# A change to a kernel

A Trainium2 kernel in raw Bass. Each change is traced through the code before it is run; then its result is given, and at the end why.

## The inputs

The reference program's inputs, by name, type and shape:

~~~text
L0_attn_x: float32 [32, 256, 128]
L0_attn_Wkqv: float32 [16, 128, 264]
L0_attn_bkqv: float32 [16, 264]
L0_attn_Wp: float32 [128, 128]
L0_attn_bp: float32 [128]
L0_ffn_gate_w: float32 [16, 128]
L0_ffn_e_bias: float32 [16]
L0_ffn_gate_proj: float32 [16, 64, 128]
L0_ffn_up_proj: float32 [16, 64, 128]
L0_ffn_down_proj: float32 [16, 128, 64]
L0_ffn_shared_gate_w: float32 [64, 128]
L0_ffn_shared_up_w: float32 [64, 128]
L0_ffn_shared_down_w: float32 [128, 64]
L1_attn_wq: float32 [128, 128]
L1_attn_wk: float32 [128, 128]
L1_attn_wv: float32 [128, 128]
L1_attn_wo: float32 [128, 128]
L1_ffn_w1: float32 [128, 512]
L1_ffn_b1: float32 [512]
L1_ffn_w2: float32 [512, 128]
L1_ffn_b2: float32 [128]
~~~

## The kernel

This version passes the check below. Parts that the changes do not touch are left out, as marked.

~~~python
from contextlib import ExitStack
import concourse.bass as bass
from concourse import mybir
ALU = mybir.AluOpType
ACT = mybir.ActivationFunctionType
F32 = mybir.dt.float32
BF16 = mybir.dt.bfloat16
F32R = mybir.dt.float32r
AX_X = mybir.AxisListType.X
P = 128
H = 16
DH = P // H
N = 256
TB = N // P
VW = DH + 1
LN_EPS = 1e-5
E = 16
# ... lines 18 to 26 left out
TC = CHUNK // P
WIDTH = 512
WB = WIDTH // P
# ... lines 30 to 33 left out
R_BP, R_EB, R_B2, R_WIDTH = 0, P, P + E, 2 * P + E
# ... lines 35 to 46 left out
    def sb(self, name, shape, dt=F32):
        return self.stack.enter_context(self.nc.sbuf_tensor(name, shape, dt))
# ... lines 49 to 52 left out
def load_and_fold(nc, io, keep, tiles):
    with ExitStack() as stack:
# ... lines 55 to 60 left out
        ones_row = m.sb("ones_row", [1, P])
# ... lines 62 to 77 left out
        x_in = [m.sem(f"x_in{half}") for half in range(2)]
# ... lines 79 to 107 left out
        job(DVE_COPY, P, R_WIDTH, [(slice(0, R_WIDTH), ones_row[:, :], bias_row[:, :])], keep.biases[:, :])
# ... lines 109 to 124 left out
        with nc.Block() as block:
            @block.sync
            def _(sp):
# ... lines 128 to 132 left out
                for dst, src in (
# ... lines 134 to 138 left out
                    (bias_row[:, R_B2:R_B2 + P], row("L1_ffn_b2")),
# ... lines 140 to 165 left out
            def _(pool):
                nc.gpsimd.memset(eps[:, :], LN_EPS).then_inc(eps_set, 1)
                nc.gpsimd.memset(ones_row[:, :], 1.0).then_inc(ones_set, 1)
                for g in range(H // 4):
                    flat = lambda part: part[:, 4 * g:4 * g + 4, :].rearrange("p a b -> p (a b)")
                    pool.wait_ge(read_by_act, by_act(turned + g))
                    nc.gpsimd.tensor_scalar(flat(keep.fold_hi), exact[:, g % 2, :], 1.0, 0.0, ALU.mult, ALU.add
# ... lines 173 to 177 left out
            def _(pe):
                pe.wait_ge(ident_in, 16)
                pe.wait_ge(consts_in, 16)
                for n, (kind, parts, cols, items, dst) in enumerate(jobs):
# ... lines 182 to 205 left out
                    for at, (c, lhsT, rhs) in enumerate(items):
                        if rhs is None:
# ... lines 208 to 303 left out
def causal_attention(nc, keep, batches):
    pairs = batches // 2
    PT = 2 * TB
# ... lines 307 to 315 left out
    with ExitStack() as stack:
# ... lines 317 to 407 left out
        def pe_values(pe, p, u, i):
# ... lines 409 to 416 left out
            for q in range(GH):
                nc.tensor.matmul(o_ps[q * ROWS:(q + 1) * ROWS, a * N:(a + 1) * N], v[:, i, a * TB, g * GH + q, :],
                                 pT[:, u % 2, q, 0:2, :], start=True, stop=False, skip_group_check=True)
            for q in range(GH):
                last = nc.tensor.matmul(o_ps[q * ROWS:(q + 1) * ROWS, a * N + P:(a + 1) * N],
                                        v[:, i, a * TB + 1, g * GH + q, :], pT[:, u % 2, q, 2, :], start=False,
                                        stop=True, skip_group_check=True)
# ... lines 424 to 471 left out
        def pool_round(hi, exact):
            nc.gpsimd.tensor_tensor(hi[:, 0:4], exact[:, 0:4], ones[:, :], ALU.mult)
            return nc.gpsimd.tensor_scalar(hi[:, 4:W2], exact[:, 4:W2], 1.0, 0.0, ALU.mult, ALU.add)
# ... lines 475 to 481 left out
        def pool_add_bias(pool, p):
            pool.wait_ge(xh_done, (p + 1) * PT)
            xs = keep.x[:, bass.ds(p * PT, PT), :]
            nc.gpsimd.tensor_tensor(xs, xs, keep.biases[:, R_BP:R_BP + P].unsqueeze(1).to_broadcast([P, PT, P]),
                                    ALU.add).then_inc(bp_added, 1)
# ... lines 487 to 501 left out
        def dve_max(dve, p, s):
# ... lines 503 to 508 left out
            for q in range(heads):
                scores = s_ps[kind][:, q * width:(q + 1) * width]
                last = nc.vector.tensor_tensor_reduce(out=scores, in0=scores, in1=keep.mask[:, N - width:N], scale=-1.0,
                                                      scalar=3.4e38, op0=ALU.add, op1=ALU.min,
# ... lines 513 to 528 left out
        def dve_normalise(dve, p, t):
# ... lines 530 to 534 left out
            nc.vector.tensor_tensor(attn[:, t, :].rearrange("p (h e) -> p h e", h=H), by_head[:, :, 0:DH],
                                    rec[:, t, :].unsqueeze(2).to_broadcast([P, H, DH]), ALU.mult
                                    ).then_inc(attn_done, 1)
        def dve_residual(dve, p):
            dve.wait_ge(proj_ready, p + 1)
            dve.wait_ge(bp_added, p + 1)
            xs = keep.x[:, bass.ds(p * PT, PT), :]
            nc.vector.tensor_tensor(xs, misc[:, :].rearrange("p (t d) -> p t d", t=PT), xs, ALU.add
# ... lines 543 to 562 left out
        END = pairs - 1
# ... lines 564 to 710 left out
def moe(nc, keep, tiles):
# ... lines 712 to 729 left out
    with ExitStack() as stack:
# ... lines 731 to 805 left out
        def pe_down(pe, n):
# ... lines 807 to 812 left out
            for t in range(TC):
                last = nc.tensor.matmul(y_ps[:, t * P:(t + 1) * P], inter[0:rows, q, t * P:(t + 1) * P],
                                        keep.downT[0:rows, j, :], start=(j == 0 and t == 0),
                                        stop=(j == BLOCKS - 1), skip_group_check=True)
# ... lines 817 to 853 left out
        def dve_route(dve, r, part):
# ... lines 855 to 860 left out
            def group_ranks(d):
# ... lines 862 to 864 left out
                then(v.tensor_tensor(grank[:, :, hi], grank[:, :, hi], gtest[:, :, lo], ALU.add))
# ... lines 866 to 868 left out
            if part == 0:
# ... lines 870 to 873 left out
                bias = keep.biases[:, R_EB:R_EB + E].unsqueeze(1).to_broadcast([P, T2, E])
                then(v.tensor_tensor(choice[:, :, :], score[:, :, :], bias, ALU.add))
                half = choice[:, :, :].rearrange("p t (q a) -> p (t q) a", a=2)
                hi2f = hi2[:, :, :, :].rearrange("p t g h -> p (t g h)")
                sum2f = sum2[:, :, :, :].rearrange("p t g h -> p (t g h)")
                v.tensor_tensor(hi2f, half[:, :, 0], half[:, :, 1], ALU.max)
                then(v.tensor_tensor(sum2f, half[:, :, 0], half[:, :, 1], ALU.add))
                hi2p = hi2[:, :, :, :].rearrange("p t g h -> p (t g) h")
                sum2p = sum2[:, :, :, :].rearrange("p t g h -> p (t g) h")
                v.tensor_tensor(gs, hi2p[:, :, 0], hi2p[:, :, 1], ALU.add)
                then(v.tensor_tensor(gt, sum2p[:, :, 0], sum2p[:, :, 1], ALU.max))
                then(v.tensor_tensor(gs, gs, gt, ALU.max))
                then(v.tensor_copy(grank[:, :, :], level[:, :].unsqueeze(1).to_broadcast([P, T2, NG])))
            elif part < NG:
                group_ranks(part)
            elif part == 4:
                then(v.tensor_scalar(gtest[:, :, :], grank[:, :, :], float(TOPK_GROUP), None, ALU.is_lt))
                grouped = choice[:, :, :].rearrange("p t (g a) -> p (t g) a", g=NG)
                then(v.tensor_tensor(grouped, grouped, gt.unsqueeze(2).to_broadcast([P, T2 * NG, EG]), ALU.mult))
# ... lines 893 to 895 left out
            elif part == 5:
                fourth = top[:, :, TOP_K - 1:TOP_K].to_broadcast([P, T2, E])
                v.tensor_tensor(above[:, :, :], choice[:, :, :], fourth, ALU.is_gt)
                then(v.tensor_tensor(tied[:, :, :], choice[:, :, :], fourth, ALU.is_equal))
            elif part == 6:
                v.tensor_reduce(total[:, :], above[:, :, :], AX_X, ALU.add)
                then(v.tensor_tensor_scan(out=nth[:, :], data0=run[:, :], data1=tied[:, :, :].rearrange("p t e -> p (t e)"),
                                          initial=0.0, op0=ALU.mult, op1=ALU.add))
                then(v.tensor_tensor(nths, nths, total[:, :].unsqueeze(2).to_broadcast([P, T2, E]), ALU.add))
                then(v.scalar_tensor_tensor(out=tied[:, :, :], in0=nths, scalar=float(TOP_K),
                                            in1=tied[:, :, :], op0=ALU.is_le, op1=ALU.mult))
            elif part == 7:
                then(v.tensor_tensor(above[:, :, :], above[:, :, :], tied[:, :, :], ALU.add))
                then(v.tensor_tensor(test[:, :, :], above[:, :, :], score[:, :, :], ALU.mult))
                then(v.tensor_reduce(total[:, :], test[:, :, :], AX_X, ALU.add))
            else:
                then(v.tensor_scalar(total[:, :], total[:, :], 1e-20, None, ALU.add))
                then(v.reciprocal(inv[:, :], total[:, :]))
                after(dve, w_turned, r)
                for i in range(2):
                    at = slice(i * TC, (i + 1) * TC)
                    last = v.scalar_tensor_tensor(out=weight[:, :, i, :], in0=test[:, at, :], scalar=SCALING,
                                                  in1=inv[:, at].unsqueeze(2).to_broadcast([P, TC, E]),
# ... lines 919 to 921 left out
        def dve_ahead(dve):
            for t in range(TC):
                n = TC + t
                nc.vector.tensor_scalar(xh[:, 1, t, :], keep.x[:, n, :], keep.rstd_col(n), keep.shift_col(n),
                                        ALU.mult, ALU.add).then_inc(ahead_done, 1)
            dve.wait_ge(xh_turned, 2)
            nc.vector.tensor_copy(xTs[:, 1, :], y_ps[:, :]).then_inc(ahead_done, 1)
        def dve_residual(dve, c):
            dve.wait_ge(down_done, (c + 1) * BLOCKS)
            xs = keep.x[:, c * TC:(c + 1) * TC, :]
            nc.vector.tensor_tensor(xs, y_ps[:, :].rearrange("p (t d) -> p t d", t=TC), xs, ALU.add).then_inc(res_done, 1)
# ... lines 933 to 940 left out
        with nc.Block() as block:
# ... lines 942 to 1040 left out
            def _(dve):
# ... lines 1042 to 1045 left out
                for n in range(LAST):
# ... lines 1047 to 1055 left out
                            dve.wait_ge(w_in[c % 2][j // PIECE], 32 * (c // 2 + 1))
                        dve.wait_ge(gated_done, product + 1)
                        after(dve, down_done, n - RING + 1)
                        nc.vector.tensor_tensor(inter[:, q, :], gated[:, j % 2, :], w_all[:, c % 2, j, :],
                                                ALU.mult).then_inc(inter_done, 1)
                    else:
                        dve.wait_ge(down_done, n - RING + 1)
                        nc.vector.tensor_tensor(inter[0:INTER, q, :], g_ps[q][INTER:P, :], act_g[INTER:P, q, :],
                                                ALU.mult).then_inc(inter_done, 1)
                    if j == 0 and c > 0:
                        dve_residual(dve, c - 1)
                    if j == 3 and c > 0:
                        dve_stats(dve, c - 1)
                    if j == 4 and c > 0:
                        dve_aggregate(dve, c - 1)
                    for of_pair, part in route_at.get(n, ()):
                        dve_route(dve, of_pair, part)
                dve_residual(dve, chunks - 1)
                dve_stats(dve, chunks - 1)
                dve_aggregate(dve, chunks - 1)
def hyperbolic_attention_and_mlp(nc, io, keep, y_dram, batches):
    GROUP = 4
    GROUPS = H // GROUP
    HP = H // 2
    PITCH = 64
    DROWS = 3 * DH + 4
    IROW, IROWS = 32, 6
    NORM_Q, NORM_K = 3 * DH, 3 * DH + 2
    W2 = 2 * N
# ... lines 1085 to 1096 stand in the diff
    with ExitStack() as stack:
        m = Names(nc, stack)
        xh = m.sb("xh3", [P, TB, P])
        xTs = m.sb("xTs3", [P, 2, N])
        sq = m.sb("sq", [P, TB, 2 * P])
        sides = m.sb("sides", [P, TB, 2, H])
        signs = m.sb("signs", [P, 2, TB, 2, H])
        rows = m.sb("rows", [P, 2, TB, H, PITCH], F32R)
        rowsT = m.sb("rowsT", [P, RING, 2, N], F32R)
        u = m.sb("u", [P, RING, 2 * W2])
        spare = m.sb("spare", [P, HP, 2 * W2])
        v = m.sb("v3", [P, TURN, TB, H, ROWS])
        o = m.sb("o3", [P, TURN, GROUPS, N])
        rec = m.sb("rec3", [P, TB, H])
        attn = m.sb("attn3", [P, TB, P])
        attnT = m.sb("attnT3", [P, N])
        part_stats = m.sb("part_stats3", [P, TURN, TB, 6])
        part_mv = m.sb("part_mv3", [P, TURN, TB, 2])
        eps = m.sb("eps4", [P, 1])
        std4 = m.sb("std4", [P, TURN, TB])
        rstd4 = m.sb("rstd4", [P, TURN, TB])
        xh4 = m.sb("xh4", [P, TURN, TB, P])
        hidden = m.sb("hidden", [P, WB, N])
        w1_rows = m.sb("w1_rows", [P, WIDTH])
        w1 = m.sb("w1", [P, WIDTH])
        w2 = m.sb("w2", [P, WB, P])
# ... lines 1123 to 1129 stand in the diff
        r_ps = [m.ps(f"r_ps{n}", [P, 512]) for n in range(2)]
        misc = m.ps("misc3", [P, 512])
        spread = lambda at, n, form, **by: r_ps[1][:, at:at + n].rearrange(form, **by)
        norm2 = spread(0, 64, "p (j s h) -> p j s h", s=2, h=H)
        gap = spread(64, 64, "p (j s h) -> p j s h", s=2, h=H)
        whole = spread(128, 64, "p (j s h) -> p j s h", s=2, h=H)
        inverse = spread(256, 128, "p (a j s h) -> p a j s h", a=2, s=2, h=H)
        far = spread(384, 64, "p (a j h) -> p a j h", a=2, h=H)
        S_ = m.sem
        zeroed, v_cleared, stats_done = S_("zeroed"), S_("v_cleared"), S_("stats_done3")
        var_done = S_("var_done3")
        xh_done, xh_turned, xT_done, qkv_ready = S_("xh_done3"), S_("xh_turned3"), S_("xT_done3"), S_("qkv_ready")
        hi_done, qkv_taken = S_("hi_done"), S_("qkv_taken")
        norm2_done, gap_done = S_("norm2_done"), S_("gap_done")
        sides_done, inverse_done, masked_done, far_done = S_("sides_done"), S_("inverse_done"), S_("masked_done"), S_("far_done")
        inv_hi_done, rows_done, rows_turned, rowsT_done = S_("inv_hi_done"), S_("rows_done"), S_("rows_turned"), [S_(f"rowsT_done{n}") for n in range(2)]
        pair_ready, dist_done, u_done = S_("pair_ready"), S_("dist_done"), S_("u_done")
        raised = S_("raised")
        prod_done, root_done, ln_done, w_done, pv_done = S_("prod_done"), S_("root_done"), S_("ln_done"), S_("w_done"), S_("pv_done3")
        sum_landed = [S_(f"sum_landed{n}") for n in range(HP // 2)]
        o_copied, o_turned, rec_done, attn_done = S_("o_copied3"), S_("o_turned3"), S_("rec_done3"), S_("attn_done3")
        attn_turned, attnT_done, proj_ready, res_done = S_("attn_turned3"), S_("attnT_done3"), S_("proj_ready3"), S_("res_done3")
# ... lines 1152 to 1157 stand in the diff
        def slot(i, p):
            return (i * HP + p) % RING
        def next_pair(b, p, one_after):
            if p + 1 < HP:
                return b, p + 1
            return (b + 1, 0) if one_after else None
        def pe_turn_x(pe, b):
            pe.wait_ge(xh_done, (b + 1) * TB)
            after(pe, res_done, b - 3)
            after(pe, hi_done, b * TB)
            after(pe, qkv_taken, b * TB)
            for j in range(TB):
                last = nc.tensor.transpose(misc[:, j * P:(j + 1) * P], xh[:, j, :], keep.ident)
            last.then_inc(xh_turned, 1)
        def pe_qkv(pe, b, j):
            pe.wait_ge(xT_done, b + 1)
            after(pe, hi_done, b * TB + j)
            after(pe, qkv_taken, b * TB + j)
            nc.tensor.matmul(misc[:, 0:3 * P], xTs[:, 0, j * P:(j + 1) * P], keep.qkvoT[:, 0:3, :], start=True,
                             stop=True).then_inc(qkv_ready, 1)
        def pe_turn_rows(pe, b, p):
            if p == 0:
                pe.wait_ge(rows_done, b + 1)
                after(pe, relu_done, 2 * (b - 4) - 1)
            after(pe, rowsT_done[p % 2], b * (HP // 2) + p // 2)
            for side in range(2):
                for j in range(TB):
                    at = (side * TB + j) * P
                    src = rows[:, side, j, 2 * p:2 * p + 2, :].rearrange("p h f -> p (h f)").bitcast(F32)
                    last = nc.tensor.transpose(r_ps[p % 2][:, at:at + P], src, keep.ident)
            last.then_inc(rows_turned, 1)
        def pe_pairs(pe, b, p, i):
            pe.wait_ge(rowsT_done[p % 2], b * (HP // 2) + p // 2 + 1)
            after(pe, dist_done, b * HP + p)
            after(pe, u_done, b * HP + p)
# ... lines 1193 to 1201 left out
        def pe_values(pe, b, g, i):
            pe.wait_ge(w_done, b * HP + 2 * g + 2)
# ... lines 1204 to 1209 left out
            for j in range(TB):
                for q in range(GROUP):
                    out = o_ps[q * ROWS:(q + 1) * ROWS, (g % 2) * N:(g % 2 + 1) * N]
                    at = q % 2 * W2 + j * N
                    last = nc.tensor.matmul(out, v[:, i, j, g * GROUP + q, :],
                                            u[:, slot(i, 2 * g + q // 2), at:at + N],
                                            start=(j == 0), stop=(j == TB - 1), skip_group_check=True)
# ... lines 1217 to 1234 left out
                                        keep.qkvoT[:, 3, :], start=True, stop=True)
            last.then_inc(proj_ready, 1)
        def pe_keep_busy(count):
            for n in range(count):
                nc.tensor.matmul(o_ps[:, N:2 * N], keep.ident, keep.qkvoT[:, 0:2, :], start=True, stop=True,
                                 skip_group_check=True)
        def pe_fold_w1(pe):
            pe.wait_ge(weights_in, 16 * 5)
            nc.tensor.matmul(o_ps[:, :], zsum[:, :], w1_rows[:, :], start=True, stop=False)
            nc.tensor.matmul(o_ps[:, :], last_row[:, :], b1_row[:, :], start=False, stop=True).then_inc(w1_ready, 1)
        def pe_turn_x4(pe, b, i, to, into):
            pe.wait_ge(xh4_done, (b + 1) * TB)
            for j in range(TB):
                last = nc.tensor.transpose(to[:, into + j * P:into + (j + 1) * P], xh4[:, i, j, :], keep.ident)
            last.then_inc(x4_turned, 1)
        def pe_hidden(pe, b, half, rows_read):
            if half == 0:
                pe.wait_ge(w1_folded, 1)
            pe.wait_ge(rowsT_done[half], rows_read)
            after(pe, relu_done, 2 * b - 1 + half)
            for n in range(HW):
                w = half * HW + n
                last = nc.tensor.matmul(r_ps[half][:, n * N:(n + 1) * N], w1[:, w * P:(w + 1) * P], xTs[:, 1, :], start=True,
                                        stop=True)
            last.then_inc(h_ready, 1)
        def pe_y(pe, b, copies):
            pe.wait_ge(o_copied, copies)
            pe.wait_ge(relu_done, 2 * (b + 1))
            after(pe, y_done, b)
# ... lines 1264 to 1273 stand in the diff
            for j in range(TB):
                t = b * TB + j
                nc.scalar.activation(xh[:, j, :], keep.x[:, t, :], ACT.Identity, bias=keep.shift_col(t),
                                     scale=keep.rstd_col(t)).then_inc(xh_done, 1)
        def act_xT(act, b):
            act.wait_ge(xh_turned, b + 1)
            after(act, qkv_ready, b * TB)
            nc.scalar.copy(xTs[:, 0, :], misc[:, 0:N]).then_inc(xT_done, 1)
        def act_both_xT(act, b, b4):
            act.wait_ge(xh_turned, b + 1)
            act.wait_ge(x4_turned, b4 + 1)
            after(act, qkv_ready, b * TB)
            after(act, h_ready, 2 * b4)
            nc.scalar.copy(xTs[:, :, :].rearrange("p s n -> p (s n)"), misc[:, :]).then_inc(xT_done, 1)
        def act_hi(act, b, j):
            act.wait_ge(qkv_ready, b * TB + j + 1)
            after(act, rows_turned, b * HP)
            after(act, norm2_done, b)
            by_head = lambda n: misc[:, n * P:(n + 1) * P].rearrange("p (h e) -> p h e", h=H)
            twice = lambda n: by_head(n).unsqueeze(2).to_broadcast([P, H, 2, DH])
            first = rows[:, 0, j, :, 0:2 * DH].rearrange("p h (n e) -> p h n e", n=2)
            apart = rows[:, 1, j, :, 0:4 * DH].rearrange("p h (n e) -> p h n e", n=2)[:, :, :, 0:DH]
            nc.scalar.activation(first, twice(0), ACT.Copy, scale=-4.0)
            nc.scalar.activation(apart, twice(1), ACT.Copy)
            nc.scalar.activation(sq[:, j, :], misc[:, 0:2 * P], ACT.Square).then_inc(hi_done, 1)
        def copy_rows(engine, b, p, i):
            engine.wait_ge(rows_turned, b * HP + p + 1)
            after(engine, pair_ready, b * HP + p - RING + 1)
            dst = rowsT[:, slot(i, p), :, :].rearrange("p s n -> p (s n)")
            src = r_ps[p % 2][:, :]
            ins = nc.scalar.copy(dst, src) if engine is nc.scalar else nc.vector.tensor_copy(dst, src)
            ins.then_inc(rowsT_done[p % 2], 1)
        def act_roots(act, b, p, i):
# ... lines 1307 to 1310 left out
            else:
                act.wait_ge(u_done, b * HP + p + 1)
# ... lines 1313 to 1316 left out
        def act_weights(act, b, p, i, logarithm):
            pair = u[:, slot(i, p), :]
            whole = p in PRODUCTS
            if logarithm:
                wait_sum(act, b, p)
                nc.scalar.activation(pair, pair, ACT.Ln, bias=1.0 if whole else 0.0).then_inc(ln_done, 1)
            else:
                act.wait_ge(ln_done, b * HP + p + 1)
                nc.scalar.activation(pair, pair, ACT.Exp, scale=-1.0 if whole else -2.0).then_inc(w_done, 1)
# ... lines 1326 to 1337 left out
            act.wait_ge(x4_turned, b + 1)
            after(act, h_ready, 2 * b)
            nc.scalar.copy(xTs[:, 1, :], at).then_inc(late_xT4_done, 1)
        def act_relu(act, b, half):
            act.wait_ge(h_ready, 2 * b + half + 1)
            after(act, y_ready, b)
            dst = hidden[:, half * HW:(half + 1) * HW, :].rearrange("p w n -> p (w n)")
            nc.scalar.activation(dst, r_ps[half][:, :], ACT.Relu).then_inc(relu_done, 1)
        def pool_sum(pool, b, p, i):
            pool.wait_ge(root_done, b * HP + p + 2)
            at = slot(i, p)
            nc.gpsimd.dma_start(u[:, at:at + 2, :], spare[:, p:p + 2, :], accum_op=ALU.add).then_inc(sum_landed[p // 2], 16)
        def pool_product(pool, b, p, i):
            pool.wait_ge(u_done, b * HP + p + 1)
            wait_sum(pool, b - 1, p)
            n = b * len(PRODUCTS) + PRODUCTS.index(p)
            pair, extra = u[:, slot(i, p), :], spare[:, p, :]
            nc.gpsimd.tensor_scalar(extra, pair, 1.0, 2.0, ALU.mult, ALU.add).then_inc(raised, 1)
            pool.wait_ge(raised, n + 1)
            nc.gpsimd.tensor_tensor(extra, extra, pair, ALU.mult).then_inc(prod_done, 1)
        def pool_norm(pool, b):
            pool.wait_ge(xh_turned, b)
            for j in range(TB):
                t = b * TB + j
                nc.gpsimd.tensor_scalar(xh[:, j, :], keep.x[:, t, :], keep.rstd_col(t), keep.shift_col(t),
                                        ALU.mult, ALU.add).then_inc(xh_done, 1)
        def pool_norm4(pool, b, i):
            pool.wait_ge(rstd4_done, b + 1)
            after(pool, x4_turned, b - TURN + 1)
# ... lines 1367 to 1372 stand in the diff
            after(dve, pv_done, (b - TURN + 1) * GROUPS)
            by_head = lambda n: misc[:, n * P:(n + 1) * P].rearrange("p (h e) -> p h e", h=H)
            vec.scalar_tensor_tensor(out=rows[:, 0, j, :, 2 * DH:3 * DH], in0=by_head(0), scalar=-4.0,
                                     in1=rows[:, 0, j, :, 0:DH], op0=ALU.mult, op1=ALU.subtract)
            vec.tensor_tensor(rows[:, 1, j, :, DH:2 * DH], by_head(1), rows[:, 1, j, :, 0:DH], ALU.subtract)
            vec.tensor_copy(v[:, i, j, :, 0:DH], by_head(2)).then_inc(qkv_taken, 1)
        def dve_features(dve, b):
            vec = nc.vector
            vec.tensor_reduce(r_ps[1][:, 0:64],
                              sq[:, :, :].rearrange("p j (g e) -> p (j g) e", e=DH), AX_X, ALU.add).then_inc(norm2_done, 1)
            dve.wait_ge(norm2_done, b + 1)
            vec.tensor_scalar(gap, norm2, -1.0, 1.0, ALU.mult, ALU.add).then_inc(gap_done, 1)
            vec.tensor_scalar(rows[:, 0, :, :, NORM_Q], norm2[:, :, 0, :], 2.0, None, ALU.mult)
            vec.tensor_scalar(rows[:, 1, :, :, NORM_K], norm2[:, :, 1, :], 2.0, None, ALU.mult).then_inc(gap_done, 1)
            dve.wait_ge(gap_done, 2 * b + 1)
            vec.tensor_scalar(sides[:, :, :, :], gap, -1.0, TINY, ALU.mult, ALU.max).then_inc(sides_done, 1)
            vec.tensor_scalar(signs[:, 0], gap, 0.0, None, ALU.is_ge)
            vec.tensor_scalar(signs[:, 1], gap, 0.0, None, ALU.is_lt).then_inc(sides_done, 1)
            dve.wait_ge(sides_done, 3 * b + 1)
            vec.tensor_tensor(sides[:, :, :, :], gap, sides[:, :, :, :], ALU.max).then_inc(sides_done, 1)
            dve.wait_ge(gap_done, 2 * b + 2)
            for side, at in ((0, NORM_Q), (1, NORM_K)):
                vec.scalar_tensor_tensor(out=rows[:, side, :, :, at + 1], in0=norm2[:, :, side, :], scalar=2.0,
                                         in1=rows[:, side, :, :, at], op0=ALU.mult, op1=ALU.subtract)
            dve.wait_ge(sides_done, 3 * (b + 1))
            vec.reciprocal(whole, sides[:, :, :, :]).then_inc(inverse_done, 1)
        def dve_features_end(dve, b):
            vec = nc.vector
            dve.wait_ge(inverse_done, b + 1)
            vec.tensor_tensor(inverse, whole.unsqueeze(1).to_broadcast([P, 2, TB, 2, H]), signs[:, :, :, :, :], ALU.mult
                              ).then_inc(masked_done, 1)
            dve.wait_ge(masked_done, b + 1)
            for a in range(2):
                ins = vec.scalar_tensor_tensor(out=far[:, a, :, :], in0=signs[:, 1 - a, :, 1, :], scalar=BIG,
                                               in1=inverse[:, a, :, 1, :], op0=ALU.mult, op1=ALU.add)
# ... lines 1408 to 1419 left out
        def dve_distances(dve, b, p, i):
            dve.wait_ge(pair_ready, b * HP + p + 1)
            after(dve, pv_done, b * GROUPS + p // 2 - RING // 2 + 1)
            nc.vector.tensor_scalar(u[:, slot(i, p), :], d_ps[:, :], 0.0, None, ALU.max).then_inc(dist_done, 1)
        def dve_ratio(dve, b, p, i):
            dve.wait_ge(dist_done, b * HP + p + 1)
            nc.vector.scalar_tensor_tensor(out=u[:, slot(i, p), :], in0=i_ps[:, :], scalar=1.0 / DEN_MIN,
                                           in1=u[:, slot(i, p), :], op0=ALU.min, op1=ALU.mult).then_inc(u_done, 1)
        def dve_copy_o(dve, b, n, i):
            dve.wait_ge(pv_done, b * GROUPS + 2 * n + 2)
            after(dve, o_turned, (b - TURN + 1) * TB)
            nc.vector.tensor_copy(o[:, i, 2 * n:2 * n + 2, :], o_ps[:, :].rearrange("p (g n) -> p g n", g=2)
                                  ).then_inc(o_copied, 1)
        def dve_normalise(dve, b, j):
            dve.wait_ge(o_turned, b * TB + j + 1)
            ov = misc[:, :].rearrange("p (h r) -> p h r", h=H)
            nc.vector.reciprocal(rec[:, j, :], ov[:, :, DH]).then_inc(rec_done, 1)
            dve.wait_ge(rec_done, b * TB + j + 1)
            after(dve, attn_turned, b)
            nc.vector.tensor_tensor(attn[:, j, :].rearrange("p (h e) -> p h e", h=H), ov[:, :, 0:DH],
                                    rec[:, j, :].unsqueeze(2).to_broadcast([P, H, DH]), ALU.mult
                                    ).then_inc(attn_done, 1)
        def dve_residual(dve, b):
            dve.wait_ge(proj_ready, b + 1)
            xs = keep.x[:, bass.ds(b * TB, TB), :]
            nc.vector.tensor_tensor(xs, misc[:, N:2 * N].rearrange("p (t d) -> p t d", t=TB), xs, ALU.add
                                    ).then_inc(res_done, 1)
        def dve_stats(b, i):
            for j in range(TB):
                nc.vector.bn_stats(part_stats[:, i, j, :], keep.x[:, b * TB + j, :]).then_inc(stats_done, 1)
        def dve_aggregate(b, i):
            for j in range(TB):
                nc.vector.bn_aggr(part_mv[:, i, j, :], part_stats[:, i, j, :]).then_inc(var_done, 1)
        def dve_rstd4(dve, b, i):
# ... lines 1454 to 1459 stand in the diff
                                    ).then_inc(y_done, 1)
        def over_batches(engine, body):
            def turn(r, some):
                for i in range(some):
                    b = TURN * r + i
                    known = isinstance(b, int)
                    before = lambda n: not known or b >= n
                    behind = lambda n: not known or b + n < batches
                    body(b, i, before(1), before(2), before(3), before(4), before(5), behind(1), behind(2))
            whole = batches // TURN
            for r in range(2):
                turn(r, TURN)
            with engine.Fori(2, whole) as r:
                turn(r, TURN)
            turn(whole, batches % TURN)
        def written_out(body):
            for b in range(batches):
                body(b, b % TURN, b >= 1, b >= 2, b >= 3, b >= 4, b >= 5, b + 1 < batches, b + 2 < batches)
        END = batches - 1
        with nc.Block() as block:
            @block.tensor
            def _(pe):
                pe_turn_x(pe, 0)
                for j in range(TB):
                    pe_qkv(pe, 0, j)
                for p in range(EARLY_ROWS):
                    pe_turn_rows(pe, 0, p)
                pe_pairs(pe, 0, 0, 0)
                pe_fold_w1(pe)
                def body(b, i, one_before, two_before, three_before, four_before, five_before, one_after, two_after):
                    for p in range(HP):
                        following = next_pair(b, p, one_after)
                        if following:
                            pe_pairs(pe, *following, i if p + 1 < HP else (i + 1) % TURN)
                        if one_after and p == 0:
                            pe_turn_x(pe, b + 1)
                        if four_before and p == 0:
                            if not one_after:
                                pe.wait_ge(res_done, b - 2)
                            pe_turn_x4(pe, b - 4, (i - 4) % TURN, misc, N)
                        if one_after and p == 1:
                            pe_qkv(pe, b + 1, 0)
                        for r in {0: (5, 6), 1: (7,)}.get(p, ()):
                            pe_turn_rows(pe, b, r)
                        if four_before and p == HIDDEN_AT[1]:
                            pe_hidden(pe, b - 4, 1, (b + 1) * (HP // 2))
                        if one_before and p in VALUES_AT:
                            pe_keep_busy(BUSY_AHEAD.get(p, 0))
                            pe_values(pe, b - 1, VALUES_AT.index(p), (i - 1) % TURN)
# ... lines 1509 to 1515 stand in the diff
                                pe_turn_o(pe, b - 2, p - BACK_AT, (i - 2) % TURN, b + 2 if one_after else batches)
                            if p == ATTN_AT:
                                pe_turn_attn(pe, b - 2)
# ... lines 1519 to 1525 stand in the diff
                                pe.wait_ge(o_copied, 2 * b)
                            pe_keep_busy(BUSY_BEHIND.get(p, 0))
                        if five_before and p == 0:
                            pe_y(pe, b - 5, 2 * (b - 1))
                        if four_before and p == HIDDEN_AT[0]:
                            if not one_after:
                                pe.wait_ge(late_xT4_done, 1)
                            pe_hidden(pe, b - 4, 0, (b + 1) * (HP // 2))
                over_batches(pe, body)
                after(pe, res_done, END - 1)
                def turn_o(b, j):
                    pe_turn_o(pe, b, j, b % TURN, batches)
                def hidden_of(b):
                    pe.wait_ge(late_xT4_done, b - END + 5)
                    for half in range(2):
                        pe_hidden(pe, b, half, batches * (HP // 2))
                def turn_x4(b):
                    after(pe, rowsT_done[0], batches * (HP // 2))
                    after(pe, relu_done, 2 * b)
                    pe_turn_x4(pe, b, b % TURN, r_ps[0], 0)
                copies = 2 * batches
                pe_y(pe, END - 4, copies - 2)
                for j in range(TB):
                    turn_o(END - 1, j)
                turn_x4(END - 3)
                pe_turn_attn(pe, END - 1)
                hidden_of(END - 3)
                pe_project(pe, END - 1)
                pe_y(pe, END - 3, copies - 2)
                after(pe, y_done, END - 2)
                for g in range(GROUPS):
                    pe_values(pe, END, g, END % TURN)
                after(pe, res_done, END)
                turn_o(END, 0)
                turn_x4(END - 2)
                turn_o(END, 1)
                pe_turn_attn(pe, END)
                hidden_of(END - 2)
                pe_project(pe, END)
                turn_x4(END - 1)
                pe_y(pe, END - 2, copies)
                hidden_of(END - 1)
                turn_x4(END)
                pe_y(pe, END - 1, copies)
                hidden_of(END)
                pe_y(pe, END, copies)
            @block.scalar
            def _(act):
                act_norm(act, 0)
                act_xT(act, 0)
                act_norm(act, 1)
                act.wait_ge(zeroed, 4)
                for j in range(TB):
# ... lines 1579 to 1588 stand in the diff
                        nc.scalar.preload_act_table_set("natural_log_exp_and_others")
                    if one_after:
                        if four_before:
                            act_both_xT(act, b + 1, b - 4)
                        else:
                            act_xT(act, b + 1)
                    elif four_before:
# ... lines 1596 to 1607 stand in the diff
                        act_roots(act, b, p, i)
                        if two_before and p == 5:
                            act_attnT(act, b - 2)
                        if one_after and p == 4:
                            copy_rows(act, b + 1, ROWS_BY_SCALAR[0], (i + 1) % TURN)
                over_batches(act, body)
                nc.scalar.preload_act_table_set("natural_log_exp_and_others")
                act_late_xT4(act, END - 3, r_ps[0][:, 0:N])
                for p in range(0, HP, 2):
                    weights(END, END % TURN, p)
                    if p == 0:
                        for half in range(2):
                            act_relu(act, END - 3, half)
                        act_attnT(act, END - 1)
                nc.scalar.preload_act_table_set("sqrt_and_others")
                for b in (END - 2, END - 1):
                    act_std4(act, b, b % TURN)
                act_late_xT4(act, END - 2, r_ps[0][:, 0:N])
                act_attnT(act, END)
                for half in range(2):
                    act_relu(act, END - 2, half)
                act_late_xT4(act, END - 1, r_ps[0][:, 0:N])
                for half in range(2):
                    act_relu(act, END - 1, half)
                act_std4(act, END, END % TURN)
                act_late_xT4(act, END, r_ps[0][:, 0:N])
                for half in range(2):
                    act_relu(act, END, half)
            @block.gpsimd
            def _(pool):
                nc.gpsimd.memset(rows[:, :, :, :, :].bitcast(F32), 0.0).then_inc(v_cleared, 1)
                nc.gpsimd.memset(v[:, :, :, :, DH:ROWS], 0.0).then_inc(v_cleared, 1)
                pool.wait_ge(v_cleared, 2)
                nc.gpsimd.memset(rows[:, 0, :, :, NORM_K:NORM_K + 2].bitcast(F32), 1.0).then_inc(zeroed, 1)
# ... lines 1642 to 1660 stand in the diff
                    wait_sum(pool, END, p)
            @block.vector
            def _(dve):
                dve.wait_ge(zeroed, 4)
                for j in range(TB):
                    dve_lo(dve, 0, j, 0)
                dve_features(dve, 0)
                dve_features_end(dve, 0)
                for p in (1, 2):
                    copy_rows(dve, 0, p, 0)
                dve_distances(dve, 0, 0, 0)
                def body(b, i, one_before, two_before, three_before, four_before, five_before, one_after, two_after):
                    for p in range(HP):
                        if p == 3 and three_before:
                            dve.wait_ge(res_done, b - 2)
                        if p == 4 and three_before:
                            dve.wait_ge(stats_done, (b - 2) * TB)
                        dve_ratio(dve, b, p, i)
                        if p == 0 and three_before:
# ... lines 1680 to 1686 stand in the diff
                        if p == 4 and three_before:
                            dve_aggregate(b - 3, i)
                        if p == 6 and three_before:
                            dve_rstd4(dve, b - 3, i)
                        if one_before and p == 4:
                            dve_copy_o(dve, b - 1, 0, (i - 1) % TURN)
# ... lines 1693 to 1699 stand in the diff
                        if two_before and BACK_AT + 1 <= p < BACK_AT + 1 + TB:
                            dve_normalise(dve, b - 2, p - BACK_AT - 1)
                        if one_before and p == 6:
                            dve_copy_o(dve, b - 1, 1, (i - 1) % TURN)
                        if one_after and p == 7:
                            for r in (1, 2):
                                copy_rows(dve, b + 1, r, (i + 1) % TURN)
                        following = next_pair(b, p, one_after)
                        if following:
                            dve_distances(dve, *following, i if p + 1 < HP else (i + 1) % TURN)
                over_batches(dve, body)
                last = lambda b: b % TURN
                def dve_moments(b):
                    dve.wait_ge(res_done, b + 1)
                    dve_stats(b, last(b))
                    dve.wait_ge(stats_done, (b + 1) * TB)
                    dve_aggregate(b, last(b))
                dve_residual(dve, END - 2)
                dve_y(dve, END - 4)
                dve_moments(END - 2)
                for j in range(TB):
                    dve_normalise(dve, END - 1, j)
                dve_residual(dve, END - 1)
                dve_moments(END - 1)
                dve_y(dve, END - 3)
                for n in range(2):
                    dve_copy_o(dve, END, n, last(END))
                for b in (END - 2, END - 1):
                    dve_rstd4(dve, b, last(b))
# ... lines 1729 to 1737 left out
            def _(sp):
# ... lines 1739 to 1743 left out
                sp.dma_start(w2[:, :, :], io["L1_ffn_w2"].rearrange("(w p) d -> p w d", p=P)).then_inc(weights_in, 16)
# ... lines 1745 to 1749 left out
class Kept:
    def __init__(self, m, tiles):
# ... lines 1752 to 1758 left out
        self.biases = m.sb("biases", [P, R_WIDTH])
# ... lines 1760 to 1777 left out
        keep = Kept(Names(nc, stack), tiles)
# ... lines 1779 to 1827 left out
~~~

## The check

Each version is built for the chip and then run in the instruction-level simulator with its race detector on. The run must end, and the outputs must be finite and agree with the reference within bounds. A version can fail by a data race, a semaphore race, a deadlock, NaN or inf, wrong values, a read of memory that it has not written, or a refusal by the build. The simulator fills memory that was never written with NaN and refuses most reads of bytes that still belong to an earlier tile.

## Change 1, to the kernel above

~~~diff
--- before.py
+++ after.py
@@ -1085,12 +1085,13 @@
     RING = 12
     TURN = 3
     PRODUCTS = (0, 1, 2, 3, 4, 5)
-    SUMS_BEHIND = {5: (0, 2, 4, 6)}
+    SUMS_BEHIND = {5: (0, 2, 4)}
     ROWS_BY_SCALAR = (0, 3)
     EARLY_ROWS = 5
     VALUES_AT = (2, 3, 4, 5)
     BACK_AT, ATTN_AT, PROJECT_AT = 4, 6, 7
     HIDDEN_AT = (1, 3)
+    FEATURES_AT = 5
     BUSY_AHEAD, BUSY_BEHIND = {5: 1}, {4: 4, 7: 1}
     HW = WB // 2
     NORM_BEHIND, NORM4_BEHIND = 2, 5
@@ -1123,7 +1124,6 @@
         b1_row = m.sb("b1_row", [1, WIDTH])
         zsum = m.sb("zsum4", [P, P])
         last_row = m.sb("last_row4", [1, P])
-        ones_row = m.sb("ones_row4", [1, P])
         d_ps = m.ps("d_ps", [P, 2 * W2])
         i_ps = m.ps("i_ps", [P, 2 * W2])
         o_ps = m.ps("o_ps3", [P, 512])
@@ -1152,6 +1152,7 @@
         weights_in, w1_ready, w1_folded, rows_set = S_("weights_in4"), S_("w1_ready"), S_("w1_folded"), S_("rows_set4")
         std4_done, rstd4_done, xh4_done, x4_turned = S_("std4_done"), S_("rstd4_done"), S_("xh4_done"), S_("x4_turned")
         late_xT4_done, h_ready, relu_done = S_("late_xT4_done"), S_("h_ready"), S_("relu_done")
+        b2_added = S_("b2_added")
         y_ready, y_done, y_stored = S_("y_ready"), S_("y_done"), S_("y_stored")
         def wait_sum(engine, b, p):
             after(engine, sum_landed[p // 2], 16 * (b + 1))
@@ -1264,10 +1265,8 @@
             for j in range(TB):
                 out = o_ps[:, N + j * P:N + (j + 1) * P]
                 for w in range(WB):
-                    nc.tensor.matmul(out, hidden[:, w, j * P:(j + 1) * P], w2[:, w, :], start=(j == 0 and w == 0),
-                                     stop=False, skip_group_check=True)
-                last = nc.tensor.matmul(out, ones_row[:, :], keep.biases[0:1, R_B2:R_B2 + P], start=False, stop=True,
-                                        skip_group_check=True)
+                    last = nc.tensor.matmul(out, hidden[:, w, j * P:(j + 1) * P], w2[:, w, :], start=(j == 0 and w == 0),
+                                            stop=(w == WB - 1), skip_group_check=True)
             last.then_inc(y_ready, 1)
         def act_norm(act, b):
             after(act, xh_turned, b)
@@ -1367,6 +1366,10 @@
             for j in range(TB):
                 nc.gpsimd.tensor_scalar(xh4[:, i, j, 0:P - 1], keep.x[:, b * TB + j, 0:P - 1], part_mv[:, i, j, 0:1],
                                         rstd4[:, i, j:j + 1], ALU.subtract, ALU.mult).then_inc(xh4_done, 1)
+            pool.wait_ge(xh4_done, (b + 1) * TB)
+            xs = keep.x[:, b * TB:(b + 1) * TB, :]
+            nc.gpsimd.tensor_tensor(xs, xs, keep.biases[:, R_B2:R_B2 + P].unsqueeze(1).to_broadcast([P, TB, P]), ALU.add
+                                    ).then_inc(b2_added, 1)
         def dve_lo(dve, b, j, i):
             vec = nc.vector
             dve.wait_ge(hi_done, b * TB + j + 1)
@@ -1454,6 +1457,7 @@
             dve.wait_ge(std4_done, b + 1)
             nc.vector.reciprocal(rstd4[:, i, :], std4[:, i, :]).then_inc(rstd4_done, 1)
         def dve_y(dve, b):
+            dve.wait_ge(b2_added, b + 1)
             dve.wait_ge(y_ready, b + 1)
             xs = keep.x[:, bass.ds(b * TB, TB), :]
             nc.vector.tensor_tensor(xs, o_ps[:, N:2 * N].rearrange("p (t d) -> p t d", t=TB), xs, ALU.add
@@ -1509,7 +1513,7 @@
                         if one_after:
                             if p == 2:
                                 pe_qkv(pe, b + 1, 1)
-                            for r in {5: (0,), 6: (1,), 7: (3,)}.get(p, ()):
+                            for r in {6: (0,), 7: (2, 3)}.get(p, ()):
                                 pe_turn_rows(pe, b + 1, r)
                         if two_before:
                             if BACK_AT <= p < BACK_AT + TB:
@@ -1519,7 +1523,7 @@
                             if p == PROJECT_AT:
                                 pe_project(pe, b - 2)
                         if one_after:
-                            for r in {6: (2,), 7: (4,)}.get(p, ()):
+                            for r in {6: (1,), 7: (4,)}.get(p, ()):
                                 pe_turn_rows(pe, b + 1, r)
                         if one_before:
                             if p == HP - 1:
@@ -1579,10 +1583,13 @@
                     act_hi(act, 0, j)
                 copy_rows(act, 0, ROWS_BY_SCALAR[0], 0)
                 act_fold_w1(act)
-                def weights(b, i, p):
-                    for logarithm in (True, False):
-                        for n in range(2):
-                            act_weights(act, b, p + n, i, logarithm)
+                def weights(b, i, p, relu_of=None):
+                    for n in range(2):
+                        act_weights(act, b, p + n, i, True)
+                    if relu_of is not None:
+                        act_relu(act, relu_of, 1)
+                    for n in range(2):
+                        act_weights(act, b, p + n, i, False)
                 def body(b, i, one_before, two_before, three_before, four_before, five_before, one_after, two_after):
                     copy_rows(act, b, ROWS_BY_SCALAR[1], i)
                     if one_before:
@@ -1596,12 +1603,11 @@
                         act_late_xT4(act, b - 4, misc[:, N:2 * N])
                     for p in range(0, HP, 2):
                         if one_before:
-                            weights(b - 1, (i - 1) % TURN, p)
+                            weights(b - 1, (i - 1) % TURN, p, b - 4 if four_before and p == 4 else None)
                         if one_after and p in (0, 2):
                             act_hi(act, b + 1, p // 2)
                         if four_before and p == 2:
-                            for half in range(2):
-                                act_relu(act, b - 4, half)
+                            act_relu(act, b - 4, 0)
                     if three_before:
                         act_std4(act, b - 3, i)
                     for p in range(HP):
@@ -1642,19 +1648,21 @@
                 nc.gpsimd.memset(rows[:, 1, :, :, NORM_Q:NORM_Q + 2].bitcast(F32), 1.0).then_inc(zeroed, 1)
                 nc.gpsimd.memset(v[:, :, :, :, DH:VW], 1.0).then_inc(zeroed, 2)
                 nc.gpsimd.memset(eps[:, :], LN_EPS).then_inc(rows_set, 1)
-                nc.gpsimd.memset(ones_row[:, :], 1.0)
                 nc.gpsimd.memset(xh4[:, :, :, :], 1.0).then_inc(rows_set, 1)
                 pool.wait_ge(rows_set, 2)
                 def body(b, i, one_before, two_before, three_before, four_before, five_before, one_after, two_after):
                     for p in PRODUCTS:
                         pool_product(pool, b, p, i)
+                        if p == 0 and one_before:
+                            pool_sum(pool, b - 1, HP - 2, (i - 1) % TURN)
                         if p == NORM_BEHIND and two_after:
                             pool_norm(pool, b + 2)
+                        for n in SUMS_BEHIND.get(p, ()):
+                            pool_sum(pool, b, n, i)
                         if p == NORM4_BEHIND and three_before:
                             pool_norm4(pool, b - 3, i)
-                        for n in SUMS_BEHIND.get(p, ()):
-                            pool_sum(pool, b, n, i)
                 written_out(body)
+                pool_sum(pool, END, HP - 2, END % TURN)
                 for b in (END - 2, END - 1, END):
                     pool_norm4(pool, b, b % TURN)
                 for p in range(0, HP, 2):
@@ -1680,7 +1688,7 @@
                             dve_residual(dve, b - 3)
                         for r in {0: (4,), 1: (5, 6), 2: (7,)}.get(p, ()):
                             copy_rows(dve, b, r, i)
-                        if p == 1 and five_before:
+                        if p == 2 and five_before:
                             dve_y(dve, b - 5)
                         if p == 3 and three_before:
                             dve_stats(b - 3, i)
@@ -1693,7 +1701,7 @@
                         if one_after:
                             if p in (2, 4):
                                 dve_lo(dve, b + 1, p // 2 - 1, (i + 1) % TURN)
-                            if p == 4:
+                            if p == FEATURES_AT:
                                 after(dve, relu_done, 2 * (b - 3))
                                 dve_features(dve, b + 1)
                                 dve_features_end(dve, b + 1)
~~~

### Trace

1. The diff in order.
 - Constants: `SUMS_BEHIND` loses pair 6, and `FEATURES_AT = 5` is new.
 - `ones_row` (SBUF) and its memset go.
 - The semaphore `b2_added` is new.
 - `pe_y` loses its bias matmuls, and `stop` moves to w=3 (bank `o_ps`).
 - `pool_norm4` adds b2 into `keep.x`, and `dve_y` waits for it.
 - `pe_turn_rows(b+1, r)` moves: 0 and 1 at p=6, then 2, 3 and 4 at p=7 (`r_ps`).
 - `weights` carries `act_relu(.,1)` between Ln and Exp of pairs 4 and 5. `act_relu(.,0)` stays after pair 2.
 - Pool issues the sum of pair 6 after the next batch's product 0, and the other sums before `pool_norm4`.
 - `dve_y` goes from p=1 to p=2, and the features from p=4 to p=5.

2. Removal of `ones_row`. Its only printed users were the deleted matmul and memset. `rows_set` had two increments (eps, xh4) and still has two; `wait_ge(rows_set, 2)` is met. `load_and_fold` has its own `ones_row`.

3. `pe_y` flags. j=0,w=0 has start=True and clears the bits of the whole `o_ps` bank on all four quadrants. The j=1 columns then find clear bits and overwrite at w=0, and w=1..3 add. The Trainium skill's PSUM page gives this idiom for disjoint columns. `last` is j=1,w=3, and matmuls complete in order, so `y_ready` covers both halves.

4. Bias values. Does Pool see b2 on all partitions? The job `(slice(0, R_WIDTH), ones_row, bias_row)` with P rows makes 128 copies of 272 columns. `R_B2 = 144`, so columns 144..271 fit. `pool_add_bias` already reads another part of this tensor on Pool. All operands are fp32 SBUF, legal for Pool, and the broadcast is [P, 2, 128] against xs [P, 2, 128].

5. Ordering around `keep.x`. For batch 0, the add waits `xh4_done >= 2`, the two `tensor_scalar` reads of x. DVE's statistics reads finish before `stats_done` is waited for; aggregation, std and `rstd4_done` follow, and Pool waits `rstd4_done`. The layer norm therefore sees x without b2. `dve_y(0)` waits `b2_added >= 1`, then adds y. Body b on Pool makes count b-2, and `dve_y(b-5)` needs b-4, already produced two bodies earlier. In the tail `dve_y(END-3)` needs END-2, made in body END. The last three come from the tail `pool_norm4` calls. One incrementer, each wait a plain count: closed.

6. Sum of pair 6. In body b: `pool_product(b,0)`, then `pool_sum(b-1, 6)` waits `root_done >= (b-1)*8+8`, which is all roots of b-1. Could this form a ring? ACT's Ln of (b-1,6) waits `sum_landed[3] >= 16*b`. Pool needs `u_done >= 8b+1`, from DVE's first ratio in body b. That needs distances(b,0) at the end of body b-1, whose pv count is 4b-5, a value of batch b-2. None needs ACT's weights of b-1. Product 0 also waits the sum of (b-1,0), issued in body b-1. Closed. At END, the sum is issued before the tail norms, and ACT's tail weights receive it.

7. Is pair 6's data intact until then? The slot of (b-1,6) is reused 12 pairs later, behind `pv_done`, which follows the Exp. `spare[:,6:8]` is rewritten by roots(b,6), issued on ACT after its wait on `sum_landed[3]`. Each `sum_landed` has one DMA in flight per batch and ACT waits for it in between, so the DMA page's warning about two transfers sharing a semaphore does not apply.

8. Sums before `pool_norm4`. Pool in body b waits roots 0..5. Root 5 on ACT follows `copy_rows(b+1,0)`, which needs PE's turn at p=6, which needs `rows_done` from DVE p=5. DVE p=5 needs `relu_done`, earlier on ACT. `xh4_done` of b-3 is first needed at PE p=0 of body b+1. No ring.

9. ReLU split. PE hidden half 0 is at p=1, half 1 at p=3. ACT runs relu 0, Ln(4,5), relu 1, Exp(4,5). Counts for b=4: relu_done becomes 1, then 2. Features wait `2*(b-3)` = 2, so bank `r_ps[1]` is read out before DVE writes it. `pe_turn_rows(5,0)` waits `2*(5-4)-1` = 1, relu 0, for bank 0. Turn 1 into bank 1 follows `rows_done`, after the features. PE values g=2 at p=4 wait for the Exp, which waits only for hidden half 1 at p=3. Relu is in every table set. Closed.

10. Row turns. Order 0,1,2,3,4 keeps `rows_turned` sequential. PE p=7: pairs(b+1,0) wait for row 0 (ACT copy) and ratio(b,7). Turn 2 waits for the row 0 copy. Turn 3 waits for row 1, copied by DVE at p=7 once `rows_turned` is 8(b+1)+2, already given at p=6. Turn 4 waits for row 2, copied by DVE after turn 2. DVE's p=6 work (ratio, `dve_rstd4`, copy_o, normalise, distances(b,7)) needs PE only up to pairs(b,7) at p=6, and ACT std4. Row 3 is copied by ACT at the start of body b+1 after count +4, and turn 5 follows. The cycle is open everywhere.

11. Features at p=5: `sq` is complete, since `dve_lo(b+1,1)` at p=4 waits `hi_done`. The norms' bank has no PE writer between p=3 and turn 1 at p=6. The end of the feature work is left out; its own gating is unchanged.

12. `dve_y` at p=2. It reads `o_ps`. Does PE write that bank meanwhile? PE p=2 issues pairs(b,3), waiting `u_done` of pair 2, then `pe_values(b-1,0)` writes `o_ps[:, 0:N]`. Before, `dve_y` at p=1 preceded ratio(b,2) on DVE, so `u_done` implied it. Now `dve_y` is after ratio(b,2), so `u_done` no longer covers it. Protection must come from a `y_done` wait in `pe_values`, whose lines 1204 to 1209 are left out. The tail writes `after(pe, y_done, END-2)` before `pe_values(END, ...)`; that is one batch further than the body needs, so it fits either case. `pe_y` waits `after(pe, y_done, b)` but runs in the next body. Undecided by print; if no wait exists, a bank conflict is possible. With a wait, no ring: `dve_y(b-5)` needs `y_ready` from PE p=0 and row 7 from PE p=1.

13. Weighing. Sums, bias, ReLU and turns close by count. The riskiest access is the `dve_y` read of `o_ps` against values g=0, whose deciding lines are not printed. No printed line shows a fault, so a pass is forecast, with a PSUM race as the main alternative.

Verdict before the run: it passes the check (chance of passing: 69 in 100).

### Result

The version passed the check. It also gave the right result on a Trainium2 chip.

## Why change 1 passed

A near version deadlocked:

~~~text
DeadlockException: Deadlock detected!
simulate(): machine quiescent with 44 timeline(s) still parked — deadlock:
  core 0 I-14827: parked on SemWait { wait: SyncWait { sync_type: semaphore, id: 224, ant_name: Some("w_done"), wait_mode: sem_ge_imm, wait_value: Some(256), wait_reg: None }, receive_overhead_ns: 29 }
  core 0 I-16044: parked on SemWait { wait: SyncWait { sync_type: semaphore, id: 229, ant_name: Some("sum_landed3"), wait_mode: sem_ge_imm, wait_value: Some(512), wait_reg: None }, receive_overhead_ns: 8 }
[cut]
~~~

From that version to this one:

~~~diff
--- before.py
+++ after.py
@@ -1663,7 +1663,7 @@
                             pool_norm4(pool, b - 3, i)
                 written_out(body)
+                pool_sum(pool, END, HP - 2, END % TURN)
                 for b in (END - 2, END - 1, END):
                     pool_norm4(pool, b, b % TURN)
-                pool_sum(pool, END, HP - 2, END % TURN)
                 for p in range(0, HP, 2):
                     wait_sum(pool, END, p)
~~~

The deferred sum of pair 6 could most easily have broken at the end, where no next body issues it. The passing version puts `pool_sum(pool, END, HP - 2, END % TURN)` ahead of the tail `pool_norm4` calls. The near version puts it behind them.

Its message gives `w_done` at 256 and `sum_landed3` at 512. Since 256 = 8·31 + 8 and 512 = 16·32, these fit `pe_values(END, 3)` and ACT's `wait_sum` for pair 6, with END = 31. The parked waits of Pool and DVE are cut, so the rest of the ring comes from the code:
- Pool's `pool_norm4(END-2)` waits `rstd4_done` >= 30.
- DVE reaches `dve_rstd4(END-2)` only after `dve_copy_o(END, 1)`, which needs `pv_done` 128 from `pe_values(END, 3)`.
- ACT also issues `act_std4(END-2)` only after the last `weights`.
- Those weights wait for the sum that Pool has not issued.

With the sum first, Pool waits only `root_done` >= 256, from roots of the loop body, and the ring is open. The deciding rule comes from the code: a queue stopped at a wait does not issue what stands behind it. In the body the sum stands after product 0, which needs no weights of the previous batch.

The trace in hindsight. The forecast was right. Step 6 decided it: "the sum is issued before the tail norms". It names the line but does not test the opposite order, whose ring runs through `rstd4_done`, `dve_copy_o` and `pe_values(END, 3)`.

Step 9 is false in "the Exp, which waits only for hidden half 1": each Exp also has `act.wait_ge(ln_done, b * HP + p + 1)`, and its Ln waits the sum. The conclusion stands.

Step 12 left the `y_done` guard of `pe_values` open on left-out lines. The pass shows no conflict was reported between `dve_y` at p=2 and those matmuls; the guarding line itself stays unprinted. Step 7 relied on unprinted `act_roots` lines and step 11 on the unprinted end of the features.

To carry over. When a DMA's issue is deferred to a later body, trace its copy in the epilogue separately: every wait placed before it on the issuing queue must be reachable without the data that the DMA delivers.
